# A change to a kernel

A Trainium2 kernel in Tile. Each change is traced through the code before it is run; then its result is given, and at the end why.

## The inputs

From the reference program:

~~~python
kernel_name = 'mk_gnn_ffn_d4_gnn_r16_0d3869'
~~~

The reference program's inputs, by name, type and shape:

~~~text
x: float32 [625, 768]
src: int32 [10625]
dst: int32 [10625]
L0_gnn_W: float32 [64, 64]
L0_gnn_attn_l: float32 [1, 12, 64]
L0_gnn_attn_r: float32 [1, 12, 64]
L0_gnn_W_res: float32 [64, 64]
L0_ffn_router_w: float32 [8, 768]
L0_ffn_w1: float32 [8, 768, 192]
L0_ffn_w2: float32 [8, 192, 768]
L1_gnn_W: float32 [768, 768]
L1_gnn_b: float32 [768]
L1_ffn_norm1_w: float32 [768]
L1_ffn_norm1_b: float32 [768]
L1_ffn_qkv_w: float32 [2304, 768]
L1_ffn_qkv_b: float32 [2304]
L1_ffn_proj_w: float32 [768, 768]
L1_ffn_proj_b: float32 [768]
L1_ffn_norm2_w: float32 [768]
L1_ffn_norm2_b: float32 [768]
L1_ffn_w_gate: float32 [768, 8]
L1_ffn_W1: float32 [8, 768, 192]
L1_ffn_b1: float32 [8, 192]
L1_ffn_W2: float32 [8, 192, 768]
L1_ffn_b2: float32 [8, 768]
L2_gnn_W1: float32 [768, 768]
L2_gnn_b1: float32 [768]
L2_gnn_W2: float32 [768, 768]
L2_gnn_b2: float32 [768]
L2_ffn_phi: float32 [4, 1024, 768]
L2_ffn_w1: float32 [4, 768, 192]
L2_ffn_b1: float32 [4, 192]
L2_ffn_w2: float32 [4, 192, 768]
L2_ffn_b2: float32 [4, 768]
L3_gnn_W1: float32 [768, 2048]
L3_gnn_a1_src: float32 [4, 512]
L3_gnn_a1_dst: float32 [4, 512]
L3_gnn_b1: float32 [2048]
L3_gnn_W2: float32 [2048, 768]
L3_gnn_a2_src: float32 [1, 768]
L3_gnn_a2_dst: float32 [1, 768]
L3_gnn_b2: float32 [768]
L3_ffn_router_w: float32 [8, 768]
L3_ffn_up_w: float32 [8, 768, 192]
L3_ffn_down_w: float32 [8, 192, 768]
~~~

## The kernel

This version passes the check below. Parts that the changes do not touch are left out, as marked.

~~~python
from contextlib import ExitStack
import numpy as np
import concourse.bass as bass
import concourse.tile as tile
from concourse import mybir
# ... lines 6 to 11 stand in the diff
AX = mybir.AxisListType
N = 625
P = 125
NT = N // P
D = 768
KD = D // 128
NC = 10625 // P
NEXP = 8
FF = 192
NF = NEXP * FF // 128
BIG = 1e30
class Net:
# ... lines 24 to 32 stand in the diff
            tc.tile_pool(name="psum", bufs=4, space=bass.MemoryType.PSUM)
        )
        self.ident = self.const.tile([128, 128], F32, name="ident")
        make_identity(nc, self.ident)
        self.ones = self.const.tile([128, 128], F32, name="ones")
# ... lines 38 to 43 stand in the diff
            out=self.lower, in_=self.lower, compare_op=ALU.is_gt, fill=0.0, base=0,
            pattern=[[1, NEXP], [-1, NEXP]], channel_multiplier=0,
        )
        self.x = self.const.tile([P, NT, D], F32, name="x")
        nc.sync.dma_start(self.x, a["x"].rearrange("(t p) d -> p t d", p=P))
        self.AT = self.const.tile([P, NT, N], F32, name="AT")
        self.dinv = self.const.tile([P, NT], F32, name="dinv")
    def ps(self):
        return self.psum.tile([128, 1024], F32, tag="ps", name="ps")
    @staticmethod
    def nv(t, rows, cols=P):
        return t[:rows, 0 : NT * 128].rearrange("p (t c) -> p t c", c=128)[:, :, :cols]
    @staticmethod
    def hv(t, rows, cols=D // 2):
        return t[:rows].rearrange("p (h c) -> p h c", c=512)[:, :, :cols]
    @staticmethod
    def n3(t):
        return t.rearrange("p (t c) -> p t c", c=P)
    def copy(self, out, in_):
        self.turn ^= 1
        if self.turn:
            self.nc.vector.tensor_copy(out, in_)
        else:
            self.nc.scalar.copy(out, in_)
    def mm_nodes(self, pv, lhs, rhs):
        n = len(lhs)
        for s in (slice(0, 4), slice(4, 5)):
            for i in range(n):
                self.nc.tensor.matmul(
                    pv[:, s, :], lhs[i], rhs[i][:, s, :], start=i == 0, stop=i == n - 1
                )
# ... lines 75 to 78 left out
    def spread(self, col, rows):
        p = self.ps()
        pv = self.nv(p, rows)
        for t in range(NT):
            self.nc.tensor.transpose(
                pv[:, t, :], col(t).to_broadcast([P, rows]), self.ident[:P, :P]
            )
        return pv
    def row(self, name, cols, src=None):
        r = self.rows.tile([P, cols], F32, tag="row", name="row")
        self.nc.sync.dma_start(r, (self.a[name] if src is None else src).to_broadcast([P, cols]))
        return r
    def column(self, name, k):
        c = self.small.tile([128, k], F32, tag="column", name="column", bufs=6)
        self.nc.sync.dma_start(c, self.a[name])
        return c
    def weight(self, src, k, cols):
        w = self.wp.tile([128, k, cols], F32, tag="w", name="w")
        self.nc.sync.dma_start(w, src.rearrange("(k p) c -> p k c", p=128))
        return w
    def layernorm(self, src, dst):
        nc = self.nc
        st = self.small.tile([P, NT, 12], F32, tag="ln_st", name="ln_st")
        mv = self.small.tile([P, NT, 2], F32, tag="ln_mv", name="ln_mv")
        rstd = self.small.tile([P, NT], F32, tag="ln_r", name="ln_r")
        for t in range(NT):
            for h in range(2):
                nc.vector.bn_stats(
                    st[:, t, 6 * h : 6 * h + 6], src[:, t, h * (D // 2) : (h + 1) * (D // 2)]
                )
            nc.vector.bn_aggr(mv[:, t, :], st[:, t, :])
        nc.scalar.activation(rstd, mv[:, :, 1], AF.Sqrt, bias=self.eps[:P])
        nc.vector.reciprocal(rstd, rstd)
        for t in range(NT):
            nc.vector.tensor_scalar(
                dst[:, t, :], src[:, t, :], mv[:, t, 0:1], rstd[:, t : t + 1],
                ALU.subtract, ALU.mult,
            )
    def transposed(self, src, dst, scale=None, bias=None):
        nc = self.nc
        for k in range(dst.shape[1]):
            pv = self.nv(self.ps(), 128)
            for t in range(NT):
                nc.tensor.transpose(
                    pv[:, t, :], src[:, t, k * 128 : (k + 1) * 128], self.ident[:P, :P]
                )
            if scale is None:
                self.copy(self.n3(dst[:, k, :]), pv)
            else:
                nc.vector.tensor_scalar(
# ... lines 129 to 168 stand in the diff
            at = self.AT[:, t, t * P : (t + 1) * P]
            nc.gpsimd.tensor_tensor(at, at, self.ident[:P, :P], ALU.add)
        p = self.ps()
        for t in range(NT):
            self.mm(
                p[:P, t : t + 1],
                [self.AT[:, s, t * P : (t + 1) * P] for s in range(NT)],
                [self.ones[:P, 0:1]] * NT,
            )
        nc.scalar.activation(self.dinv, p[:P, 0:NT], AF.Sqrt)
        nc.vector.reciprocal(self.dinv, self.dinv)
    def neighbour_mask(self, pool):
        nc = self.nc
        mb = pool.tile([P, NT, N], BF16, name="mb")
        for t in range(NT):
            pv = self.nv(self.ps(), P)
            for s in range(NT):
                nc.tensor.transpose(
                    pv[:, s, :], self.AT[:, s, t * P : (t + 1) * P], self.ident[:P, :P]
                )
            nc.vector.tensor_scalar(self.n3(mb[:, t, :]), pv, 0.5, -BIG, ALU.is_lt, ALU.mult)
        return mb
    def gat_prepare(self, pool, mb, a1, a2, H):
        nc = self.nc
        m = pool.tile([P, NT, H], F32, name="gat_m")
        with self.tc.tile_pool(name="junk", bufs=2) as jp:
            for h in range(H):
                pv = self.spread(lambda t: a1[:, t, h : h + 1], P)
                for t in range(NT):
                    junk = jp.tile([P, N], F32, name="junk")
                    nc.vector.tensor_tensor_reduce(
                        self.n3(junk), pv, self.n3(mb[:, t, :]), 1.0, -3e38, ALU.add, ALU.max,
                        m[:, t, h : h + 1],
                    )
        u = pool.tile([P, NT, H], F32, name="gat_u")
        v = pool.tile([P, NT, H], F32, name="gat_v")
        b1 = pool.tile([P, NT, H], F32, name="gat_b1")
        nc.vector.tensor_tensor(u, m, a2, ALU.add)
        nc.vector.scalar_tensor_tensor(m, u, 0.2, u, ALU.mult, ALU.max)
        nc.vector.tensor_tensor(u, a2, m, ALU.subtract)
        nc.vector.scalar_tensor_tensor(v, a2, 0.2, m, ALU.mult, ALU.subtract)
        nc.vector.tensor_scalar(b1, a1, 0.2, None, ALU.mult)
        return u, v, b1
    def gat_weights(self, ptp, tmpp, a1, uvb, h):
        nc = self.nc
        u, v, b1 = uvb
        uv = self.spread(lambda t: u[:, t, h : h + 1], P)
        vv = self.spread(lambda t: v[:, t, h : h + 1], P)
        w = ptp.tile([P, NT, N], F32, tag="gat_w", name="gat_w")
        for s in range(NT):
            tmp = tmpp.tile([P, N], F32, tag="gat_t", name="gat_t")
            nc.scalar.activation(self.n3(tmp), vv, AF.Identity, bias=b1[:, s, h : h + 1])
            nc.vector.scalar_tensor_tensor(
                self.n3(w[:, s, :]), uv, a1[:, s, h : h + 1], self.n3(tmp), ALU.add, ALU.max
            )
        wf = w.rearrange("p t n -> p (t n)")
        nc.vector.tensor_scalar(wf, wf, 0.0, None, ALU.min)
        nc.scalar.activation(wf, wf, AF.Exp)
# ... lines 227 to 288 stand in the diff
                        p[:, t, :],
                        [w[:, s, t * P : (t + 1) * P] for s in range(NT)],
                        [ft[:, s, h, :] for s in range(NT)],
                    )
                rden = self.small.tile([P, NT, 1], F32, tag="rden", name="rden")
                nc.vector.tensor_scalar(rden, p[:, :, DH : DH + 1], 1e-16, None, ALU.max)
                nc.vector.reciprocal(rden, rden)
                o = tmpp.tile([P, NT, DH], F32, tag="o", name="o")
                nc.vector.tensor_tensor(
                    o, p[:, :, 0:DH], rden.to_broadcast([P, NT, DH]), ALU.mult
                )
                hs = slice(h * DH, (h + 1) * DH)
                nc.gpsimd.tensor_tensor(o, o, res[:, :, hs], ALU.add)
# ... lines 302 to 307 stand in the diff
        nc.sync.dma_start(rw, self.a[router].rearrange("(k p) e -> p k e", p=128))
        p = self.ps()[:P, 0 : NT * NEXP].rearrange("p (t e) -> p t e", e=NEXP)
        for t in range(NT):
            self.mm(
                p[:, t, :],
                [xT[:, k, t * P : (t + 1) * P] for k in range(KD)],
                [rw[:, k, :] for k in range(KD)],
            )
        sp = self.small
        lg = sp.tile([P, NT, NEXP], F32, tag="lg", name="lg")
        nc.vector.tensor_copy(lg, p)
        c4 = [P, NT, NEXP, NEXP]
        mine = lg.unsqueeze(3).to_broadcast(c4)
        other = lg.unsqueeze(2).to_broadcast(c4)
        gt = sp.tile(c4, F32, tag="gt", name="gt", bufs=1)
        eq = sp.tile(c4, F32, tag="eq", name="eq", bufs=1)
        nc.vector.tensor_tensor(gt, other, mine, ALU.is_gt)
        nc.vector.tensor_tensor(eq, other, mine, ALU.is_equal)
        nc.vector.tensor_tensor(
            eq.rearrange("p t e f -> p t (e f)"), eq.rearrange("p t e f -> p t (e f)"),
            self.lower[:P].rearrange("p e f -> p (e f)").unsqueeze(1).to_broadcast(
                [P, NT, NEXP * NEXP]
            ),
            ALU.mult,
        )
        nc.vector.tensor_tensor(gt, gt, eq, ALU.add)
        rank = sp.tile([P, NT, NEXP], F32, tag="rank", name="rank")
        nc.vector.tensor_reduce(rank, gt, AX.X, ALU.add)
        top = sp.tile([P, NT, 1], F32, tag="top", name="top")
        nc.vector.tensor_reduce(top, lg, AX.X, ALU.max)
        nc.vector.tensor_tensor(lg, lg, top.to_broadcast([P, NT, NEXP]), ALU.subtract)
        nc.scalar.activation(lg, lg, AF.Exp)
        den = sp.tile([P, NT, 1], F32, tag="den", name="den")
        if over_all:
            nc.vector.tensor_reduce(den, lg, AX.X, ALU.add)
        nc.vector.scalar_tensor_tensor(
            lg.rearrange("p t e -> p (t e)"), rank.rearrange("p t e -> p (t e)"), 1.5,
            lg.rearrange("p t e -> p (t e)"), ALU.is_lt, ALU.mult,
        )
        if not over_all:
            nc.vector.tensor_reduce(den, lg, AX.X, ALU.add)
        nc.vector.reciprocal(den, den)
        nc.vector.tensor_tensor(lg, lg, den.to_broadcast([P, NT, NEXP]), ALU.mult)
        pv = self.nv(self.ps(), NEXP)
        for t in range(NT):
            nc.tensor.transpose(pv[:, t, :], lg[:, t, :], self.ident[:P, :P])
        gT = pool.tile([NEXP, N], F32, name="gT")
        nc.vector.tensor_copy(self.n3(gT), pv)
        return gT
    def experts(self, xT, router, over_all, w1, w2, gelu, b1=None, b2=None, last=False):
        nc, tc, a, x = self.nc, self.tc, self.a, self.x
        with tc.tile_pool(name="moe", bufs=1) as big, tc.tile_pool(name="moe_t", bufs=2) as tp:
            sel = big.tile([NEXP, NEXP * FF], F32, name="sel")
            nc.gpsimd.memset(sel, 1.0)
            nc.gpsimd.affine_select(
                out=sel, in_=sel, compare_op=ALU.is_ge, fill=0.0, base=0,
                pattern=[[1, NEXP * FF]], channel_multiplier=-FF,
            )
            nc.gpsimd.affine_select(
                out=sel, in_=sel, compare_op=ALU.is_ge, fill=0.0, base=FF - 1,
                pattern=[[-1, NEXP * FF]], channel_multiplier=FF,
            )
            bc = self.column(b1, NF) if b1 else None
            if b2:
                b2t = big.tile([NEXP, D], F32, name="b2t")
                nc.sync.dma_start(b2t, a[b2])
            gT = self.gates(big, xT, router, over_all)
            hg = big.tile([128, NF, N], F32, name="hg")
            for c in range(NF):
                if c % 4 == 0:
                    w = self.weight(a[w1][:, c * 128 : c * 128 + 512], KD, 512)
                cs = slice(c % 4 * 128, c % 4 * 128 + 128)
# ... lines 380 to 390 left out
            for j in range(3):
                cs = slice(j * 256, (j + 1) * 256)
# ... lines 393 to 405 left out
    def ffn(self, *args, **kw):
        with self.tc.tile_pool(name="ffn", bufs=1) as fp:
            xT = fp.tile([128, KD, N], F32, name="xT")
            with self.tc.tile_pool(name="ffn_n", bufs=1) as np_:
                xn = np_.tile([P, NT, D], F32, name="xn")
# ... lines 411 to 413 left out
    def L0_ffn(self):
# ... lines 415 to 417 left out
    def project(self, hT, w, hs):
        nc = self.nc
        for j in range(2):
            cs = slice(j * 384, (j + 1) * 384)
            wt = self.weight(self.a[w][:, cs], KD, 384)
            for t in range(NT):
                p = self.ps()[:P, 0:384]
                self.mm(
                    p,
                    [hT[:, k, t * P : (t + 1) * P] for k in range(KD)],
                    [wt[:, k, :] for k in range(KD)],
                )
                nc.vector.tensor_scalar(hs[:, t, cs], p, self.dinv[:, t : t + 1], None, ALU.mult)
    def gather(self, hs, bias):
        nc, x = self.nc, self.x
        b = self.row(bias, D)
        for t in range(NT):
            pv = self.hv(self.ps(), P)
            for j in range(2):
                self.mm(
                    pv[:, j, :],
                    [self.AT[:, s, t * P : (t + 1) * P] for s in range(NT)],
                    [hs[:, s, j * 384 : (j + 1) * 384] for s in range(NT)],
                )
            xv = x[:, t, :].rearrange("p (h c) -> p h c", c=384)
            nc.vector.scalar_tensor_tensor(
                xv, pv, self.dinv[:, t : t + 1], xv, ALU.mult, ALU.add
            )
            nc.gpsimd.tensor_tensor(x[:, t, :], x[:, t, :], b, ALU.add)
    def L1_gnn(self):
        with self.tc.tile_pool(name="g1", bufs=1) as gp:
            xn = gp.tile([P, NT, D], F32, name="xn")
            xT = gp.tile([128, KD, N], F32, name="xT")
# ... lines 451 to 455 left out
    def L2_gnn(self):
        nc = self.nc
        with self.tc.tile_pool(name="g2", bufs=1) as gp, self.tc.tile_pool(name="g2t", bufs=2) as tp:
            xn = gp.tile([P, NT, D], F32, name="xn")
            xT = gp.tile([128, KD, N], F32, name="xT")
# ... lines 461 to 469 left out
            for k in range(KD):
# ... lines 471 to 476 left out
                tmp = tp.tile([128, N], F32, tag="tmp", name="tmp")
# ... lines 478 to 481 left out
    def L1_ffn(self):
        nc, tc, a, x = self.nc, self.tc, self.a, self.x
        H, DH = 12, 64
        with tc.tile_pool(name="f1", bufs=1) as fp:
# ... lines 486 to 488 left out
            with ExitStack() as ctx:
# ... lines 490 to 494 left out
                with tc.tile_pool(name="f1n", bufs=1) as np_:
# ... lines 496 to 500 left out
                for j in range(2):
# ... lines 502 to 504 left out
                    for t in range(NT):
# ... lines 506 to 511 left out
                        cs = slice(j * 384, (j + 1) * 384)
# ... lines 513 to 516 left out
                ptp = ctx.enter_context(tc.tile_pool(name="probsT", bufs=2))
                for c in range(H // 2):
# ... lines 519 to 528 left out
                    for i in range(2):
                        pv = self.nv(self.ps(), 128)
                        cs = slice(c % 2 * 128, c % 2 * 128 + 128)
# ... lines 532 to 536 left out
                    for r in range(2):
# ... lines 538 to 540 left out
                        for t in range(NT):
# ... lines 542 to 544 left out
                            st = self.small.tile([P, 3], F32, tag="sm", name="sm", bufs=4)
# ... lines 546 to 566 left out
                for j in range(2):
                    cs = slice(j * 384, (j + 1) * 384)
# ... lines 569 to 580 left out
            with tc.tile_pool(name="f1m", bufs=1) as mp:
                zT = mp.tile([128, KD, N], F32, name="zT")
                nw, nb = self.column("L1_ffn_norm2_w", KD), self.column("L1_ffn_norm2_b", KD)
                with tc.tile_pool(name="f1z", bufs=1) as zp:
# ... lines 585 to 591 left out
    def L2_ffn(self):
        nc, tc, a, x = self.nc, self.tc, self.a, self.x
        NE, NS, HF = 4, 1024, 96
        with ExitStack() as ctx:
            big = ctx.enter_context(tc.tile_pool(name="f2", bufs=1))
            rm = big.tile([P, NT, NE], F32, name="rm")
            Z = big.tile([HF + 1, NE, 2, N], F32, name="Z")
            with ExitStack() as c1:
                b1 = c1.enter_context(tc.tile_pool(name="f2e", bufs=1))
                ltp = c1.enter_context(tc.tile_pool(name="f2l", bufs=11))
                tp = c1.enter_context(tc.tile_pool(name="f2t", bufs=2))
                xn = b1.tile([P, NT, D], F32, name="xn")
                xT = b1.tile([128, KD, N], F32, name="xT")
# ... lines 605 to 607 left out
                for e in range(NE):
# ... lines 609 to 615 left out
                    for g in range(2):
# ... lines 617 to 620 left out
                        for j in range(4):
# ... lines 622 to 627 left out
                            st = self.small.tile([128, 3], F32, tag="sm2", name="sm2", bufs=4)
# ... lines 629 to 686 left out
            HW = D // 2 + 1
            acc = ap.tile([P, NT, 2, HW], F32, name="acc")
# ... lines 689 to 727 left out
    def attend_dots(self, tp, h, row, dst):
        junk = tp.tile(list(h.shape), F32, tag="dot", name="dot")
# ... lines 730 to 732 left out
    def L3_gnn(self):
        nc, tc, a, x = self.nc, self.tc, self.a, self.x
        H, HD = 4, 512
        HH = HD // 2
        K2 = H * HD // 128
        with ExitStack() as ctx:
            big = ctx.enter_context(tc.tile_pool(name="g3", bufs=1))
            x2T = big.tile([128, K2, N], F32, name="x2T")
            with ExitStack() as c1:
                hp = c1.enter_context(tc.tile_pool(name="g3h", bufs=1))
                hh = hp.tile([P, NT, H, 2, HH + 1], F32, name="hh")
                nc.gpsimd.memset(hh[:, :, :, 0, HH : HH + 1], 1.0)
                a1 = hp.tile([P, NT, H], F32, name="a1")
                a2 = hp.tile([P, NT, H], F32, name="a2")
                with tc.tile_pool(name="g3x", bufs=1) as xp, tc.tile_pool(
                    name="g3t", bufs=2
                ) as tp:
                    xT = xp.tile([128, KD, N], F32, name="xT")
                    with tc.tile_pool(name="g3n", bufs=1) as np_:
                        xn = np_.tile([P, NT, D], F32, name="xn")
# ... lines 753 to 772 left out
                with tc.tile_pool(name="g3m", bufs=1) as mp:
                    mb = self.neighbour_mask(mp)
                    uvb = self.gat_prepare(hp, mb, a1, a2, H)
                ptp = c1.enter_context(tc.tile_pool(name="g3w", bufs=2))
                tmpp = c1.enter_context(tc.tile_pool(name="g3tmp", bufs=2))
                for h in range(H):
                    w = self.gat_weights(ptp, tmpp, a1, uvb, h)
                    b = self.row(None, HD, a["L3_gnn_b1"][:, h * HD : (h + 1) * HD])
                    for t in range(NT):
                        ns = slice(t * P, (t + 1) * P)
                        p = self.ps()
# ... lines 784 to 790 left out
                        rden = self.small.tile([P, 1], F32, tag="rden1", name="rden1")
                        nc.vector.tensor_scalar(rden, p[:P, HH : HH + 1], 1e-16, None, ALU.add)
                        nc.vector.reciprocal(rden, rden)
                        z = tmpp.tile([P, HD], F32, tag="z", name="z")
                        nc.vector.scalar_tensor_tensor(
                            z.rearrange("p (c f) -> p c f", c=2), pv, rden,
                            b.rearrange("p (c f) -> p c f", c=2), ALU.mult, ALU.add,
                        )
                        m = tmpp.tile([P, HD], F32, tag="zm", name="zm")
                        nc.vector.tensor_scalar(m, z, 0.0, None, ALU.min)
                        nc.scalar.activation(m, m, AF.Exp)
                        nc.vector.tensor_scalar(z, z, 0.0, -1.0, ALU.max, ALU.add)
                        nc.gpsimd.tensor_tensor(z, z, m, ALU.add)
                        tv = self.ps()[:, 0:512].rearrange("p (k c) -> p k c", c=128)[:, :, :P]
                        for k in range(4):
                            nc.tensor.transpose(
                                tv[:, k, :], z[:, k * 128 : (k + 1) * 128], self.ident[:P, :P]
                            )
                        self.copy(x2T[:, 4 * h : 4 * h + 4, ns], tv)
            hp = ctx.enter_context(tc.tile_pool(name="g3b", bufs=1))
            tp = ctx.enter_context(tc.tile_pool(name="g3bt", bufs=2))
            h2 = hp.tile([P, NT, 2, 385], F32, name="h2")
            nc.gpsimd.memset(h2[:, :, 0, 384:385], 1.0)
            for j in range(4):
                w = self.weight(a["L3_gnn_W2"][:, j * 192 : (j + 1) * 192], K2, 192)
                for t in range(NT):
                    p = self.ps()[:P, 0:192]
# ... lines 818 to 822 left out
                    self.copy(h2[:, t, j // 2, j % 2 * 192 : j % 2 * 192 + 192], p)
            a1 = hp.tile([P, NT, 1], F32, name="a1b")
            a2 = hp.tile([P, NT, 1], F32, name="a2b")
            for n, dst in (("L3_gnn_a2_src", a1), ("L3_gnn_a2_dst", a2)):
                r = self.row(n, D).rearrange("p (c f) -> p c f", c=2)
                for t in range(NT):
                    self.attend_dots(tp, h2[:, t, :, 0:384], r, dst[:, t, :])
            mb = self.neighbour_mask(hp)
            uvb = self.gat_prepare(hp, mb, a1, a2, 1)
            w = self.gat_weights(hp, tp, a1, uvb, 0)
            b = self.row("L3_gnn_b2", D)
            for t in range(NT):
                ns = slice(t * P, (t + 1) * P)
                p = self.ps()
                for c, cols in ((0, 385), (1, 384)):
                    self.mm(
                        p[:P, 512 * c : 512 * c + cols],
                        [w[:, s, ns] for s in range(NT)],
                        [h2[:, s, c, 0:cols] for s in range(NT)],
                    )
                rden = self.small.tile([P, 1], F32, tag="rden1", name="rden1")
                nc.vector.tensor_scalar(rden, p[:P, 384:385], 1e-16, None, ALU.add)
                nc.vector.reciprocal(rden, rden)
                xv = x[:, t, :].rearrange("p (h c) -> p h c", h=2)
                nc.vector.scalar_tensor_tensor(
                    xv, self.hv(p, P), rden, xv, ALU.mult, ALU.add
# ... lines 849 to 855 stand in the diff
    def cols(v):
        return v.reshape(-1, 128).T
    def wide(w):
        return w.transpose(1, 0, 2).reshape(w.shape[1], -1)
    def tall(w):
        return w.reshape(-1, w.shape[-1])
    qkv_b = i["L1_ffn_qkv_b"]
    return {
        "x": i["x"],
        "src": i["src"].reshape(P, NC),
        "dst": i["dst"].reshape(P, NC),
        "L0_gnn_WT": i["L0_gnn_W"].T,
        "L0_gnn_W_resT": i["L0_gnn_W_res"].T,
        "L0_gnn_attn_l": i["L0_gnn_attn_l"].reshape(1, D),
        "L0_gnn_attn_r": i["L0_gnn_attn_r"].reshape(1, D),
        "L0_ffn_router": i["L0_ffn_router_w"].T,
        "L0_ffn_w1": wide(i["L0_ffn_w1"]),
        "L0_ffn_w2": tall(i["L0_ffn_w2"]),
        "L1_gnn_W": i["L1_gnn_W"],
        "L1_gnn_b": i["L1_gnn_b"].reshape(1, D),
# ... lines 876 to 878 left out
        "L1_ffn_qkv_b": qkv_b.reshape(1, 3 * D),
        "L1_ffn_qk_b": cols(qkv_b[: 2 * D]),
        "L1_ffn_proj_wT": i["L1_ffn_proj_w"].T,
        "L1_ffn_proj_b": i["L1_ffn_proj_b"].reshape(1, D),
# ... lines 883 to 892 left out
        "L2_gnn_b2": i["L2_gnn_b2"].reshape(1, D),
# ... lines 894 to 903 left out
        "L3_gnn_a2_src": i["L3_gnn_a2_src"].reshape(1, D),
        "L3_gnn_a2_dst": i["L3_gnn_a2_dst"].reshape(1, D),
        "L3_gnn_b2": i["L3_gnn_b2"].reshape(1, D),
# ... lines 907 to 910 left out
def kernel(**inputs):
# ... lines 912 to 921 left out
    out = nc.dram_tensor("out_x", (N, D), F32, kind="ExternalOutput").ap()
    with tile.TileContext(nc) as tc, ExitStack() as ctx:
# ... lines 924 to 928 left out
~~~

## The check

Each version is built for the chip and then run in the instruction-level simulator with its race detector on. The run must end, and the outputs must be finite and agree with the reference within bounds. A version can fail by a data race, a semaphore race, a deadlock, NaN or inf, wrong values, a read of memory that it has not written, or a refusal by the build. The simulator fills memory that was never written with NaN and refuses most reads of bytes that still belong to an earlier tile. Tile gives a tile its slot at its first write; tiles of one tag take their slots in the order in which the code first writes them, while other ready work may be reordered; a deadlock over slots is found when the kernel is built. The race detector takes semaphore waits and drains, with what follows from them, as order. Queue order serves between TensorE's matmuls and transposes, except in the row-tile case below; on another engine it does not order a compute instruction's write after an earlier compute instruction's read, whatever the distance. It also counts as data races, when nothing orders them, two engines on one PSUM bank and 32-partition quadrant, reads included; two matmuls from different row tiles of one tiling mode into one bank and quadrant; and two Pool instructions in which different Q7 cores both read or both write the same 16 partitions, the cores being counted from each operand's start partition. A wait on an engine's compute instruction covers its earlier compute instructions. Most reads of SBUF or PSUM bytes last written under another tensor's name are refused, padding included.

## Change 1, to the kernel above

~~~diff
--- before.py
+++ after.py
@@ -6,6 +6,7 @@
 from concourse.masks import make_identity
 F32 = mybir.dt.float32
 BF16 = mybir.dt.bfloat16
+F16 = mybir.dt.float16
 I32 = mybir.dt.int32
 AF = mybir.ActivationFunctionType
 ALU = mybir.AluOpType
@@ -24,9 +25,9 @@
     def __init__(self, ctx, tc, a, out):
         self.tc, self.nc, self.a, self.out = tc, tc.nc, a, out
         self.turn = 0
+        self.ctx = ctx
         nc = self.nc
         self.const = ctx.enter_context(tc.tile_pool(name="const", bufs=1))
-        self.wp = ctx.enter_context(tc.tile_pool(name="w", bufs=4))
         self.small = ctx.enter_context(tc.tile_pool(name="small", bufs=2))
         self.rows = ctx.enter_context(tc.tile_pool(name="rows", bufs=2))
         self.psum = ctx.enter_context(
@@ -38,6 +39,8 @@
         nc.vector.memset(self.ones, 1.0)
         self.eps = self.const.tile([128, 1], F32, name="eps")
         nc.vector.memset(self.eps, 1e-5)
+        self.tiny = self.const.tile([128, 1], F32, name="tiny")
+        nc.vector.memset(self.tiny, 2.0**-60)
         self.lower = self.const.tile([128, NEXP, NEXP], F32, name="lower")
         nc.gpsimd.memset(self.lower, 1.0)
         nc.gpsimd.affine_select(
@@ -129,40 +132,14 @@
                     self.n3(dst[:, k, :]), pv, scale[:, k : k + 1], bias[:, k : k + 1],
                     ALU.mult, ALU.add,
                 )
-    def adjacency(self):
-        nc, tc = self.nc, self.tc
-        G = 17
-        with tc.tile_pool(name="edges", bufs=1) as ep, tc.tile_pool(name="onehot", bufs=2) as op:
-            ei = ep.tile([P, 2, NC], I32, name="ei")
-            for i, n in enumerate(("src", "dst")):
-                nc.sync.dma_start(ei[:, i, :], self.a[n])
-            ef = ep.tile([P, 2, NC], F32, name="ef")
-            nc.vector.tensor_copy(ef, ei)
-            iota = ep.tile([P, N], F32, name="iota")
-            nc.gpsimd.iota(
-                iota, pattern=[[1, N]], base=0, channel_multiplier=0,
-                allow_small_or_imprecise_dtypes=True,
-            )
-            for g in range(NC // G):
-                oh = op.tile([P, 2, G, N], BF16, name="oh")
-                for c in range(G):
-                    for i in range(2):
-                        nc.vector.tensor_scalar(
-                            oh[:, i, c, :], iota, ef[:, i, g * G + c : g * G + c + 1], None,
-                            ALU.is_equal,
-                        )
-                for st in range(NT):
-                    pv = self.nv(self.ps(), P)
-                    self.mm_nodes(
-                        pv,
-                        [oh[:, 0, c, st * P : (st + 1) * P] for c in range(G)],
-                        [self.n3(oh[:, 1, c, :]) for c in range(G)],
-                    )
-                    at = self.n3(self.AT[:, st, :])
-                    if g == 0:
-                        nc.scalar.copy(at, pv)
-                    else:
-                        nc.vector.tensor_tensor(at, at, pv, ALU.add)
+    def open_weights(self):
+        self.wp = self.ctx.enter_context(self.tc.tile_pool(name="w", bufs=4, side="right"))
+    def log_counts(self, lc, pool):
+        nc = self.nc
+        none = pool.tile([P, NT, N], F32, tag="gat_w", name="none")
+        nc.vector.tensor_scalar(none, self.AT, 0.5, -BIG, ALU.is_lt, ALU.mult)
+        nc.scalar.activation(lc, self.AT, AF.Ln, bias=self.tiny[:P])
+        nc.vector.tensor_tensor(lc, lc, none, ALU.add)
     def add_loops(self):
         nc = self.nc
         for t in range(NT):
@@ -227,62 +204,253 @@
         nc.gpsimd.tensor_tensor(wf, wf, self.AT.rearrange("p t n -> p (t n)"), ALU.mult)
         return w
     def L0_gnn(self):
-        nc, tc, x = self.nc, self.tc, self.x
+        nc, tc, a, x = self.nc, self.tc, self.a, self.x
         H, DH = 12, 64
+        NW = N + 1
         with ExitStack() as ctx:
             big = ctx.enter_context(tc.tile_pool(name="g0", bufs=1))
-            mb = self.neighbour_mask(big)
-            wb = big.tile([128, 256], F32, name="wb")
-            nc.gpsimd.memset(wb, 0.0)
-            for i, n in enumerate(("L0_gnn_WT", "L0_gnn_W_resT")):
-                for j in range(2):
-                    nc.sync.dma_start(
-                        wb[64 * j : 64 * j + 64, 128 * i + 64 * j : 128 * i + 64 * j + 64],
-                        self.a[n],
-                    )
             ft = big.tile([P, NT, H, DH + 1], F32, name="ft")
             res = big.tile([P, NT, D], F32, name="res")
-            a1 = big.tile([P, NT, H], F32, name="a1")
-            a2 = big.tile([P, NT, H], F32, name="a2")
             nc.gpsimd.memset(ft[:, :, :, DH : DH + 1], 1.0)
-            with tc.tile_pool(name="g0x", bufs=1) as xp, tc.tile_pool(name="g0t", bufs=2) as tp:
-                xn = xp.tile([P, NT, D], F32, name="xn")
-                xT = xp.tile([128, KD, N], F32, name="xT")
-                self.layernorm(x, xn)
-                self.transposed(xn, xT)
-                al, ar = self.row("L0_gnn_attn_l", D), self.row("L0_gnn_attn_r", D)
+            al = big.tile([P, NT, 2, H], F32, name="al")
+            mb = big.tile([P, NT, N], BF16, name="mb")
+            lc = big.tile([P, NT, N], F32, name="lc")
+            m = big.tile([P, NT, H], F32, name="gat_m")
+            scp = ctx.enter_context(tc.tile_pool(name="g0s", bufs=3))
+            rowp = ctx.enter_context(tc.tile_pool(name="g0r", bufs=2))
+            dram = ctx.enter_context(
+                tc.tile_pool(name="g0d", bufs=1, space=bass.MemoryType.DRAM)
+            )
+            alT = dram.tile([2 * H, N], F32, name="alT")
+            with ExitStack() as c1:
+                ep = c1.enter_context(tc.tile_pool(name="edges", bufs=1, side="right"))
+                op = c1.enter_context(tc.tile_pool(name="onehot", bufs=4, side="right"))
+                cp = c1.enter_context(tc.tile_pool(name="counts", bufs=2, side="right"))
+                xT = ep.tile([128, KD, N], F32, name="xT")
+                ei = ep.tile([P, 2, NC], I32, name="ei")
+                for i, n in enumerate(("src", "dst")):
+                    nc.scalar.dma_start(ei[:, i, :], a[n])
+                ef = ep.tile([P, 2, NC], F32, name="ef")
+                nc.vector.tensor_copy(ef, ei)
+                src = ef[:, 0, :]
+                key = ep.tile([P, NC], F32, name="key")
+                wt = ep.tile([P, NC], F32, name="wt")
+                tmp = ep.tile([P, NC], F32, name="etmp")
+                nc.vector.tensor_scalar(key, src, P - 0.5, float(-P), ALU.is_gt, ALU.mult)
+                nc.vector.tensor_tensor(key, key, src, ALU.add)
+                nc.vector.tensor_scalar(tmp, src, 3 * P - 0.5, float(-P), ALU.is_gt, ALU.mult)
+                nc.vector.tensor_tensor(key, key, tmp, ALU.add)
+                nc.vector.tensor_scalar(wt, src, P - 0.5, 4095.0, ALU.is_gt, ALU.mult)
+                for k, sign in ((2, -1), (3, 1), (4, -1)):
+                    nc.vector.tensor_scalar(
+                        tmp, src, k * P - 0.5, sign * 4095.0, ALU.is_gt, ALU.mult
+                    )
+                    nc.vector.tensor_tensor(wt, wt, tmp, ALU.add)
+                nc.vector.tensor_scalar(wt, wt, 1.0, None, ALU.add)
+                iota = ep.tile([P, NW], F16, name="iota")
+                nc.gpsimd.iota(
+                    iota, pattern=[[1, NW]], base=0, channel_multiplier=0,
+                    allow_small_or_imprecise_dtypes=True,
+                )
+                wb = ep.tile([128, KD, 260], F32, name="wb")
+                nc.gpsimd.memset(wb, 0.0)
+                w64 = ep.tile([DH, DH], F32, name="w64")
+                at64 = ep.tile([2 * H, DH], F32, name="at64")
+                for i, n in enumerate(("L0_gnn_WT", "L0_gnn_W_resT")):
+                    for j in range(2):
+                        nc.sync.dma_start(
+                            wb[64 * j : 64 * j + 64, :, 128 * i + 64 * j : 128 * i + 64 * j + 64],
+                            a[n].unsqueeze(1).to_broadcast([DH, KD, DH]),
+                        )
+                nc.sync.dma_start(w64, a["L0_gnn_WT"])
+                for i, n in enumerate(("L0_gnn_attn_l", "L0_gnn_attn_r")):
+                    nc.sync.dma_start(
+                        at64[i * H : (i + 1) * H, :], a[n].rearrange("o (h c) -> (o h) c", c=DH)
+                    )
+                def scores_map():
+                    ww = ep.tile([DH, 2, DH], F32, name="ww")
+                    att = ep.tile([DH, 2 * H], F32, name="att")
+                    p = self.ps()
+                    nc.tensor.transpose(p[:DH, 0:DH], w64, self.ident[:DH, :DH])
+                    nc.tensor.transpose(p[:DH, 64 : 64 + 2 * H], at64, self.ident[: 2 * H, : 2 * H])
+                    nc.scalar.copy(
+                        ww, p[:DH, 0:DH].unsqueeze(1).to_broadcast([DH, 2, DH])
+                    )
+                    nc.scalar.copy(att, p[:DH, 64 : 64 + 2 * H])
+                    u = self.ps()[:, 0 : 2 * H]
+                    nc.tensor.matmul(
+                        u, ww.rearrange("p a b -> p (a b)"), att, start=True, stop=True
+                    )
+                    for j in range(2):
+                        r = slice(64 * j, 64 * j + 64)
+                        nc.scalar.copy(
+                            wb[r, :, 256:260].rearrange("p k (i j) -> p k i j", j=2)[:, :, :, j],
+                            u[r].rearrange("p (i k j) -> p k i j", i=2, j=2)[:, :, :, j],
+                        )
+                st = ep.tile([P, NT, 12], F32, name="l0_st")
+                mv = ep.tile([P, NT, 2], F32, name="l0_mv")
+                rstd = ep.tile([P, NT], F32, name="l0_r")
+                def stats(t):
+                    for h in range(2):
+                        nc.vector.bn_stats(
+                            st[:, t, 6 * h : 6 * h + 6],
+                            x[:, t, h * (D // 2) : (h + 1) * (D // 2)],
+                        )
+                    nc.vector.bn_aggr(mv[:, t, :], st[:, t, :])
+                def spreads():
+                    nc.scalar.activation(rstd, mv[:, :, 1], AF.Sqrt, bias=self.eps[:P])
+                    nc.vector.reciprocal(rstd, rstd)
+                def turn(t):
+                    xn = cp.tile([P, D], F32, tag="xn", name="xn")
+                    nc.vector.tensor_scalar(
+                        xn, x[:, t, :], mv[:, t, 0:1], rstd[:, t : t + 1],
+                        ALU.subtract, ALU.mult,
+                    )
+                    pv = self.ps()[:, 0 : KD * 128].rearrange("p (k c) -> p k c", c=128)
+                    for k in range(KD):
+                        nc.tensor.transpose(
+                            pv[:, k, :P], xn[:, k * 128 : (k + 1) * 128], self.ident[:P, :P]
+                        )
+                    nc.scalar.copy(xT[:, :, t * P : (t + 1) * P], pv[:, :, :P])
+                def project(t, g):
+                    pv = self.ps()[:P].rearrange("p (k c) -> p k c", c=512)[:, :, :260]
+                    for k in range(2):
+                        nc.tensor.matmul(
+                            pv[:, k, :], xT[:, 2 * g + k, t * P : (t + 1) * P],
+                            wb[:, 2 * g + k, :], start=True, stop=True,
+                        )
+                    nc.scalar.copy(
+                        ft[:, t, 4 * g : 4 * g + 4, 0:DH].rearrange(
+                            "p (k h) c -> p k h c", h=2
+                        ),
+                        pv[:, :, 0:128].rearrange("p k (h c) -> p k h c", c=DH),
+                    )
+                    nc.scalar.copy(
+                        res[:, t, 256 * g : 256 * g + 256].rearrange("p (k c) -> p k c", c=128),
+                        pv[:, :, 128:256],
+                    )
+                    for i in range(2):
+                        nc.scalar.copy(
+                            al[:, t, i, 4 * g : 4 * g + 4].rearrange("p (k h) -> p k h", h=2),
+                            pv[:, :, 256 + 2 * i : 258 + 2 * i],
+                        )
+                def to_rows():
+                    pv = self.nv(self.ps(), 2 * H)
+                    for t in range(NT):
+                        nc.tensor.transpose(
+                            pv[:, t, :], al[:, t].rearrange("p i h -> p (i h)"),
+                            self.ident[:P, :P],
+                        )
+                    r = ep.tile([2 * H, N], F32, name="alrow")
+                    nc.scalar.copy(self.n3(r), pv)
+                    nc.sync.dma_start(alT, r)
+                pieces = {6: [scores_map]}
                 for t in range(NT):
-                    for g in range(2):
-                        p = self.ps()[:P, 0:768].rearrange("p (k c) -> p k c", c=256)
-                        for k in range(3):
-                            nc.tensor.matmul(
-                                p[:, k, :], xT[:, 3 * g + k, t * P : (t + 1) * P], wb,
-                                start=True, stop=True,
-                            )
-                        nc.vector.tensor_copy(
-                            ft[:, t, 6 * g : 6 * g + 6, 0:DH].rearrange(
-                                "p (k h) c -> p k h c", h=2
-                            ),
-                            p[:, :, 0:128].rearrange("p k (h c) -> p k h c", c=DH),
-                        )
-                        nc.scalar.copy(
-                            res[:, t, 384 * g : 384 * g + 384].rearrange(
-                                "p (k c) -> p k c", c=128
-                            ),
-                            p[:, :, 128:256],
-                        )
-                    for row, dst in ((al, a1), (ar, a2)):
-                        prod = tp.tile([P, H, DH], F32, tag="prod", name="prod")
-                        nc.gpsimd.tensor_tensor(
-                            prod, ft[:, t, :, 0:DH], row.rearrange("p (h c) -> p h c", c=DH),
-                            ALU.mult,
-                        )
-                        nc.vector.tensor_reduce(dst[:, t, :], prod, AX.X, ALU.add)
-            uvb = self.gat_prepare(big, mb, a1, a2, H)
-            ptp = ctx.enter_context(tc.tile_pool(name="g0w", bufs=2))
-            tmpp = ctx.enter_context(tc.tile_pool(name="g0tmp", bufs=3))
-            for h in range(H):
-                w = self.gat_weights(ptp, tmpp, a1, uvb, h)
+                    pieces.setdefault(18 + 2 * t, []).append(lambda t=t: stats(t))
+                pieces[28] = [spreads]
+                for t in range(NT):
+                    c = 33 + 9 * t
+                    pieces[c] = [lambda t=t: turn(t)]
+                    for g in range(3):
+                        pieces[c + 2 + 2 * g] = [lambda t=t, g=g: project(t, g)]
+                pieces[80] = [to_rows]
+                AT = self.AT
+                G = 32
+                for c0 in range(0, NC, G):
+                    cs = range(c0, min(c0 + G, NC))
+                    acc = [self.nv(self.ps(), P) for _ in range(3)]
+                    for c in cs:
+                        for piece in pieces.get(c, ()):
+                            piece()
+                        ohd = op.tile([P, NW], BF16, tag="ohd", name="ohd")
+                        nc.vector.tensor_scalar(
+                            ohd, iota, ef[:, 1, c : c + 1], wt[:, c : c + 1],
+                            ALU.is_equal, ALU.mult,
+                        )
+                        ohs = op.tile([P, 376], BF16, tag="ohs", name="ohs")
+                        nc.vector.tensor_scalar(
+                            ohs, iota[:, 0:376], key[:, c : c + 1], None, ALU.is_equal
+                        )
+                        rhs = self.n3(ohd[:, 0:N])
+                        for j in range(3):
+                            for s in (slice(0, 4), slice(4, 5)):
+                                nc.tensor.matmul(
+                                    acc[j][:, s, :], ohs[:, j * P : (j + 1) * P], rhs[:, s, :],
+                                    start=c == cs[0], stop=c == cs[-1],
+                                )
+                    first, last = c0 == 0, c0 + G >= NC
+                    for j in range(3):
+                        if j == 2:
+                            if first:
+                                nc.scalar.copy(self.n3(AT[:, 4, :]), acc[j])
+                            else:
+                                nc.vector.tensor_tensor(
+                                    self.n3(AT[:, 4, :]), self.n3(AT[:, 4, :]), acc[j], ALU.add
+                                )
+                            continue
+                        raw = cp.tile([P, N], F32, tag="raw", name="raw", bufs=3)
+                        nc.scalar.copy(self.n3(raw), acc[j])
+                        ev, od = AT[:, 2 * j, :], AT[:, 2 * j + 1, :]
+                        hi = od if first else cp.tile([P, N], F32, tag="hi", name="hi")
+                        nc.vector.tensor_scalar(
+                            hi, raw, 1.0 / 4096, -0.5 + 1.0 / 4096, ALU.mult, ALU.add
+                        )
+                        nc.vector.tensor_scalar(
+                            hi, hi, 8388608.0, -8388608.0, ALU.add, ALU.add
+                        )
+                        lo = ev if first else raw
+                        nc.vector.scalar_tensor_tensor(lo, hi, -4096.0, raw, ALU.mult, ALU.add)
+                        if not first:
+                            eng = nc.vector if last else nc.gpsimd
+                            eng.tensor_tensor(od, od, hi, ALU.add)
+                            eng.tensor_tensor(ev, ev, lo, ALU.add)
+            self.open_weights()
+            for t in range(NT):
+                pv = self.nv(self.ps(), P)
+                for s in range(NT):
+                    nc.tensor.transpose(
+                        pv[:, s, :], AT[:, s, t * P : (t + 1) * P], self.ident[:P, :P]
+                    )
+                nc.vector.tensor_scalar(self.n3(mb[:, t, :]), pv, 0.5, -BIG, ALU.is_lt, ALU.mult)
+            self.log_counts(lc, scp)
+            tmpp = ctx.enter_context(tc.tile_pool(name="g0tmp", bufs=2))
+            scs, uvs = {}, {}
+            def score(h):
+                r1 = rowp.tile([P, N], F32, tag="r1", name="r1")
+                nc.sync.dma_start(r1, alT[h : h + 1, :].to_broadcast([P, N]))
+                r2 = rowp.tile([P, N], F32, tag="r2", name="r2")
+                nc.sync.dma_start(r2, alT[H + h : H + h + 1, :].to_broadcast([P, N]))
+                w = scp.tile([P, NT, N], F32, tag="gat_w", name="gat_w")
+                for s in range(NT):
+                    nc.scalar.activation(
+                        w[:, s, :], r2, AF.Prelu, bias=al[:, s, 0, h : h + 1], alpha=0.2
+                    )
+                nc.gpsimd.tensor_tensor(
+                    w.rearrange("p t n -> p (t n)"), w.rearrange("p t n -> p (t n)"),
+                    lc.rearrange("p t n -> p (t n)"), ALU.add,
+                )
+                scs[h] = (w, r1)
+            def largest(h):
+                r1 = scs[h][1]
+                for t in range(NT):
+                    junk = tmpp.tile([P, N], F32, tag="junk", name="junk")
+                    nc.vector.tensor_tensor_reduce(
+                        junk, r1, mb[:, t, :], 1.0, -3e38, ALU.add, ALU.max, m[:, t, h : h + 1]
+                    )
+                u = self.small.tile([P, NT], F32, tag="gat_u", name="gat_u")
+                nc.vector.tensor_tensor(u, m[:, :, h], al[:, :, 1, h], ALU.add)
+                nc.vector.scalar_tensor_tensor(u, u, 0.2, u, ALU.mult, ALU.max)
+                uvs[h] = self.spread(lambda t: u[:, t : t + 1], P)
+            def weights(h):
+                w = scs[h][0]
+                w4 = w.rearrange("p t (k c) -> p t k c", c=P)
+                nc.vector.tensor_tensor(
+                    w4, w4, uvs[h].unsqueeze(1).to_broadcast([P, NT, NT, P]), ALU.subtract
+                )
+                wf = w.rearrange("p t n -> p (t n)")
+                nc.scalar.activation(wf, wf, AF.Exp)
+            def gather(h):
+                w = scs[h][0]
                 p = self.ps()[:P, 0 : NT * (DH + 1)].rearrange("p (t c) -> p t c", c=DH + 1)
                 for t in range(NT):
                     self.mm(
@@ -302,6 +470,14 @@
                 nc.vector.scalar_tensor_tensor(
                     x[:, :, hs], o, 0.0, x[:, :, hs], ALU.max, ALU.add
                 )
+            for i in range(H + 3):
+                if i < H:
+                    score(i)
+                if 0 <= i - 1 < H:
+                    largest(i - 1)
+                    weights(i - 1)
+                if 0 <= i - 2 < H:
+                    gather(i - 2)
     def gates(self, pool, xT, router, over_all):
         nc = self.nc
         rw = self.small.tile([128, KD, NEXP], F32, tag="router", name="router")
@@ -849,7 +1025,7 @@
                 )
                 nc.gpsimd.tensor_tensor(x[:, t, :], x[:, t, :], b, ALU.add)
 STAGES = [
-    "adjacency", "L0_gnn", "add_loops", "L0_ffn", "L1_gnn", "L1_ffn", "L2_gnn", "L2_ffn",
+    "L0_gnn", "add_loops", "L0_ffn", "L1_gnn", "L1_ffn", "L2_gnn", "L2_ffn",
     "L3_gnn", "L3_ffn",
 ]
 def layouts(i):
~~~

### Trace

1. Hunks in order.
 - Adds `F16`.
 - Removes `self.wp` from `__init__`, keeps `self.ctx`, and adds the const tile `tiny` = 2^-60.
 - Removes `adjacency`; adds `open_weights` (pool "w" on the right) and `log_counts` (tag "gat_w", `lc`, `AT`).
 - Rewrites `L0_gnn`: pools g0, g0s, g0r, g0d, edges, onehot, counts; three PSUM accumulators per 32-column chunk; packed weights 1 and 4096; decoding through `hi` and `lo`; side work in `pieces`; rows passed through DRAM `alT`.
 - Adds a software pipeline over 12 heads.
 - Drops "adjacency" from `STAGES`.

2. `self.wp`: does anything use it before it exists? `L0_gnn` is now first, and its printed lines call `self.open_weights()` after the edge loop. `L0_gnn` makes no call to `weight`. The pool opens after `c1` closes the other right-hand pools, so nesting holds.

3. PSUM slots. `ps()` is [128, 1024] F32 = 4 KiB = two banks; four slots fill all eight. `NC` = 85, so the chunks are 0..31, 32..63 and 64..84. Three slots go to `acc`, leaving one for pieces.
 - At c=6, `scores_map` takes `p`. `u` waits for the two ScalarE copies out of `p`, and these need nothing from `acc`.
 - At c=64, `project(3, 1)` writes its tile before the new `acc` tiles. It takes the fourth slot, and the accumulators take the three slots freed by evacuation.
 - The last piece, `to_rows`, sits at 80 < 85.
 No cycle appears.

4. Accumulation groups. `acc[j][:, 0:4]` covers columns 0..511 (bank 0) and `acc[j][:, 4:5]` starts at 512 (bank 1). There is one open group per bank, started at `cs[0]` and stopped at `cs[-1]`. The PSUM page's warning that a second `first_mm` clears another group's bits does not bite, since a piece writes only its own slot's banks.

5. One-hot encoding.
 - `key`: src 0..124 stays. 125..249 loses 125, giving 0..124. 250..374 gives 125..249. 375..499 loses 250, giving 125..249. 500..624 gives 250..374.
 - `wt`: 1, 1+4095=4096, 1, 4096, 1 over the five blocks.
 Both 1 and 4096 are exact in BF16, and iota to 625 is exact in F16. `ohs` needs 375 columns and has 376. j=0 therefore holds c0 + 4096·c1, j=1 holds c2 + 4096·c3, and j=2 holds c4. A chunk has at most 32·125 = 4000 edges, below 4096. The sums stay under 2^24, exact in FP32.

6. Decoding: does it give c1 when c1 = 0? The lines are `hi, raw, 1.0 / 4096, -0.5 + 1.0 / 4096, ALU.mult, ALU.add` and then `hi, hi, 8388608.0, -8388608.0, ALU.add, ALU.add`.
 - Take raw = 4096 + 1. The first gives 1 + 2/4096 - 0.5 = 0.50049. Adding 2^23 lands in [2^23, 2^24), where the spacing is 1, and rounds to 8388609. `hi` = 1, right.
 - Take raw = 0. The first gives -0.499756. Adding 2^23 gives 8388607.500244. That lies below 2^23, where FP32 spacing is 0.5. The nearest value is 8388607.5, and subtracting 2^23 leaves -0.5, not 0.
 The Trainium skill's VectorE page gives FP32 internal compute. Wider arithmetic between the two adds would not help either: it would leave -0.499756.

7. Following raw = 0. `lo` = -0.5·(-4096) + 0 = 2048.
 - Chunk 0 writes `od` = -0.5 and `ev` = 2048 directly into `AT`, since `first` selects `od` and `ev`.
 - Chunk 32 adds through `nc.gpsimd`: `od` -1.0, `ev` 4096.
 - Chunk 64 adds through `nc.vector`: `od` -1.5, `ev` 6144.
 With 10625 edges over 390625 cells, almost every cell has raw = 0 in every chunk. `AT[:, 1]` and `AT[:, 3]` are thus mostly -1.5, and `AT[:, 0]` and `AT[:, 2]` mostly 6144.

8. Is the negative count repaired later? `log_counts` runs `nc.scalar.activation(lc, self.AT, AF.Ln, bias=self.tiny[:P])`. The argument is -1.5 + 2^-60 = -1.5, outside the domain of the logarithm, so the result is NaN. `none` there is -1e30, and `nc.vector.tensor_tensor(lc, lc, none, ALU.add)` keeps NaN. `score` then adds `lc` into `w`, `weights` takes Exp, and `gather` multiplies every target by such weights. No clamp stands between the decode and Ln. The tiny bias protects only zero.

9. Space. In bytes per partition: const about 29.2K, rows about 6.1K, small a few K, g0 about 50.4K, g0s 37.5K, g0r 10K. This is some 138K on the left. The right holds about 28.5K (edges), 8.0K (onehot) and 18.6K (counts), or later 49.2K for "w" with 7.6K of `g0tmp` on the left. Both totals are near 195K, well under 208 KiB.

10. Operands of the rewritten code. `wb` and `res` copies read PSUM on ScalarE. GpSimd touches only SBUF (`od`, `ev`, `lc`, `w`, `o`, `res` among others). `tensor_tensor` in `weights` has one PSUM input. The scalar pointers `ef` and `wt` share F32. `u[r]` and `wb[r]` start at 0 or 64 on both sides. None of these is refused by a rule shown.

11. First writes and DRAM. `wb` is memset, then overwritten by DMA, then by `scores_map` at c=6, before `project(0, 0)` at 35. `al` is fully written by 15 projects ending at 75, before `to_rows` at 80. `alT` is written whole by one DMA and read through the same tile name, so Tile puts a wait between them. `lc`, `mb` and `m` are written before their readers.

12. Head pipeline. `scp` has 3 slots of "gat_w": the `none` tile, then heads. At trip i, `score(i)`, `weights(i-1)` and `gather(i-2)` use three tiles, and `score(3)` reuses head 0's slot, whose reader `gather(0)` was issued at trip 2. `rowp` has two slots per tag; `largest(i-2)` has already read its row before `score(i)` needs the slot. This closes without a cycle.

13. Weighing. Build, slots and ordering hold in the printed lines. The rounding fault is certain on every schedule and for every sparse graph: 2^23 as the magic constant fails for a value below zero whose nearest multiple of 0.5 is a half, such as -0.499756. Its first visible effect is the logarithm of -1.5, before any output comparison. Finite wrong values in the even blocks come alongside but rank behind. The forecast is NaN out of `log_counts`.

Verdict before the run: it produces NaN or inf (chance of passing: 6 in 100).

### Result

The version produced NaN or inf.

~~~text
NonfiniteError: dt.float32@AT_83_set:[[3125, 125], [1, 3125]]_acted has 152053 nan elements, 38.925568%
~~~

## Trying a fix

Steps 6 to 8 found this. The message's 152053 NaN elements are nearly all 156250 cells of `AT[:, 1]` and `AT[:, 3]`. The 4197 finite ones fit odd-block cells holding an edge, confirming rounding between the two adds. The constant must keep FP32 spacing 1 on both sides.

~~~diff
--- before.py
+++ after.py
@@ -397,5 +397,5 @@
                         )
                         nc.vector.tensor_scalar(
-                            hi, hi, 8388608.0, -8388608.0, ALU.add, ALU.add
+                            hi, hi, 12582912.0, -12582912.0, ALU.add, ALU.add
                         )
                         lo = ev if first else raw
~~~

For raw = 0, 12582912 - 0.499756 lies above 2^23 and rounds to 12582912, so `hi` and `lo` are 0. With a low count of at most 4000 the fraction stays between -0.49976 and 0.477, so every high count decodes exactly. Ln then sees at least 2^-60. Slots and space are unchanged. The remaining risk is a second fault in the head pipeline, which the NaN stopped from being reached; its mask, zero-degree targets and score layout check out on recount. Chance of passing: 89 in 100.

The patched version stopped with an error in the simulator.

~~~text
NotImplementedError: the simulator doesn't model ACTIVATE function Prelu
~~~

### A second try, on top of the first

The first fault is gone: the run passes the NaN raised out of `log_counts` and shows a second fault that it hid. The message says that the simulator does not model the ACTIVATE function Prelu. The only printed use is in `score`, in the line `w[:, s, :], r2, AF.Prelu, bias=al[:, s, 0, h : h + 1], alpha=0.2`, which change 1 added; step 10 did not weigh it. That line computes z = r2 + bias and gives z above zero and 0.2·z below. The repair has to supply the same value from modelled instructions. For a slope below 1 it equals max(0.2·z, z): an Identity activation with the same bias, then one VectorE `scalar_tensor_tensor` in place, the form `largest` uses on `u`. It must stand before the addition of `lc`, since the log count lies outside the slope.

~~~diff
--- before.py
+++ after.py
@@ -424,6 +424,8 @@
                 for s in range(NT):
                     nc.scalar.activation(
-                        w[:, s, :], r2, AF.Prelu, bias=al[:, s, 0, h : h + 1], alpha=0.2
-                    )
+                        w[:, s, :], r2, AF.Identity, bias=al[:, s, 0, h : h + 1]
+                    )
+                wl = w.rearrange("p t n -> p (t n)")
+                nc.vector.scalar_tensor_tensor(wl, wl, 0.2, wl, ALU.mult, ALU.max)
                 nc.gpsimd.tensor_tensor(
                     w.rearrange("p t n -> p (t n)"), w.rearrange("p t n -> p (t n)"),
~~~

Identity with a bias column and the in-place multiply-and-max both stand in the passing kernel, so no unmodelled function remains in the printed head loop. The tile `w` stays the only buffer, so slots and space are unchanged, and Tile orders the new VectorE step between ScalarE and GpSimd. The values equal the leaky slope of 0.2. What remains is that the later parts of the head pipeline and the comparison have not yet run; the score layout and the zero-degree case recount correctly. Chance of passing: 88 in 100.

The patched version passed the check.

The run confirms both mends together. The first alone stopped at Prelu, the second was not run without the first, and the patched version was not run on a chip. One sentence of the second try is wrong: in the printed lines of the passing kernel the multiply-and-max writes `m` from `u`, so it is not in place; the in-place form stands in `largest`, which change 1 added. The patch cures the rounding fault. The Prelu stop was a limit of the simulator, met by an equivalent form that gives up the slope fused into one ScalarE instruction: each head now has one more VectorE pass between ScalarE and GpSimd. The packing, the decode and the pipeline stay. That pass could also stand inside the loop over `s`.

## Why change 1 failed

The deciding rule is FP32 spacing: it is 0.5 just below 2^23 and 1 from there to 2^24, so a magic constant rounds to integers only while the sum stays in the upper range. A skill page, on VectorE, states the FP32 compute. Before the change `adjacency` summed plain one-hot products straight into `AT`; there was no packed count to split and no Ln of a count.

The second stop has another rule: the check can run only the activation functions that the simulator models. The Trainium skill's page on ScalarE's activation tables lists Prelu with a slope picked per side, so the stop does not show a fault that a chip would meet. Before the change the slope needed no Prelu: `gat_prepare` multiplied by 0.2 on VectorE for `m`, `v` and `b1`, `gat_weights` took the larger of the two branches with `ALU.max`, and its only ScalarE functions were Identity and Exp.

A chip would get the wrong counts too, with `lo` = 2048 per chunk in the low blocks for an empty cell. What its Ln returns for a negative argument is left open; not run on a chip.

The trace in hindsight. The forecast was right. Step 6 decided it, and steps 7 and 8 carried it to the Ln. The first result settles what step 8 assumed, that the simulator gives NaN for Ln of a negative value. The finite error named in steps 7 and 13, 6144 in the even blocks, comes from the same decode and is absent from the patched version, where an empty cell gives `hi` = 0 and `lo` = 0. Step 10 weighed operands but not whether the simulator models each activation function; the NaN stopped the first run before `AF.Prelu` in `score` was reached.

To carry over. When a change rounds by adding and subtracting 2^23 in FP32, work the zero case by hand: a slightly negative input falls where the spacing is 0.5 and can round to a half instead of an integer, as -0.499756 does. Then follow the result to any logarithm whose bias protects against zero alone. List too each activation function that the change brings in: an early NaN can hide one that the simulator does not model.
